# A change to a kernel

A Trainium2 kernel in raw Bass. Each change is traced through the code before it is run; then its result is given, and at the end why.

## The kernel

This version passes the check below. Parts that the changes do not touch are left out, as marked.

~~~python
from contextlib import ExitStack
import itertools
import math
import numpy as np
import concourse.bass as bass
from concourse import mybir
F32 = mybir.dt.float32
I32 = mybir.dt.int32
F32R = mybir.dt.float32r
ALU = mybir.AluOpType
ACT = mybir.ActivationFunctionType
AX = mybir.AxisListType
# ... lines 13 to 18 left out
class Scope:
# ... lines 20 to 23 left out
    def sb(self, name, shape, dtype=F32):
        return self.stack.enter_context(self.nc.sbuf_tensor(f"{self.prefix}_{name}", shape, dtype))
    def sem(self, name):
        handle = Scope.semaphores.enter_context(self.nc.semaphore(f"{self.prefix}_{name}"))
# ... lines 28 to 31 left out
class Steps:
    def __init__(self, eng, sem, base=0, per=None):
        self.eng, self.sem, self.base, self.per, self.n = eng, sem, base, per, 0
# ... lines 35 to 37 left out
    def wait(self):
        self.eng.wait_ge(self.sem, self.base + self.n)
    def link(self, instruction):
        self.did(instruction)
        self.wait()
    def end(self):
        assert self.per is None or self.n == self.per, (self.n, self.per)
def alone(eng, sem, value, passed):
    eng.wait_ge(sem, value)
# ... lines 47 to 51 left out
HERE, AHEAD, OLD = "new", "ahead", "old"
def wait(eng, sem, value):
    if not isinstance(value, int) or value > 0:
        eng.wait_ge(sem, value)
def wait_alone(eng, sem, value, passed):
    if not isinstance(value, int) or value > 0:
        alone(eng, sem, value, passed)
# ... lines 59 to 65 left out
def units(b, lag, new, old, count=16):
# ... lines 67 to 78 left out
def normalise(nc, norm, x_all, xnT_all, ident, psum, loads, loaded):
    with ExitStack() as stack:
        run = norm.runs
        norm.runs += 1
# ... lines 83 to 92 left out
        variance_ready, std_ready = norm.variance_ready, norm.std_ready
        normalised, transposed, copied = norm.normalised, norm.transposed, norm.copied
        block = stack.enter_context(nc.Block())
        @block.sync
        def _(sp):
# ... lines 98 to 100 left out
        def _(dve):
            step = Steps(dve, norm.own, run * (TILES + 3))
# ... lines 103 to 105 left out
            step.wait()
# ... lines 107 to 119 left out
        def _(pe):
# ... lines 121 to 128 left out
        def _(act):
            act.wait_ge(variance_ready, run + 1)
            act.activation(std[:], mean_var[:, :, 1], ACT.Sqrt, bias=eps[:, 0:1]).then_inc(std_ready, 1)
            with act.Fori(0, B) as b:
                for t in range(TT):
                    act.wait_ge(transposed[t], b0 + b + 1)
                    act.activation(xnT_all[:, bass.ds(b, 1), :, t * P:(t + 1) * P], psT[:, t, 0:CC, :],
                                   ACT.Copy).then_inc(copied[t], 1)
BR, NH, DH = 4, 16, 16
PAIRS_OF_HEADS, QUADS, SLOTS = NH // 2, NH // 4, 3
PAIR_RING = 4
COLS = T + P
VCOLS = 32
# ... lines 142 to 162 stand in the diff
    place = i if when == HERE else 4 + i if kind == "k" else 6 + i
    return b * ROTATED + 6 + place
def quad_at(b, at, new, old):
    if at >= 0:
        return (at, b * QUADS + at) if new else None
    return (QUADS + at, b * QUADS + at) if old else None
def attention0(nc, norm, x_all, xnT_all, ident, psum, a):
    with ExitStack() as stack:
# ... lines 171 to 192 left out
        v1 = s.sb("v1", [P, TT, NH, VCOLS])
        e = s.sb("e", [P, SLOTS, 1024])
        w = s.sb("w", [P, PAIR_RING, 2, BR, COLS])
        sumT = s.sb("sumT", [P, 2, BR * T])
        ctx = s.sb("ctx", [P, BR * TT, NH, DH + 1])
        total = s.sb("total", [P, BR * TT, NH])
# ... lines 199 to 206 stand in the diff
        rot_made, v_taken, norm_taken, turn_taken, out_taken = (
            s.sem(n) for n in ("rot_made", "v_taken", "norm_taken", "turn_taken", "out_taken"))
        rotated, ksq_ready, ln_k, knorm_ready, knormed, kheads_ready = (
            s.sem(n) for n in ("rotated", "ksq_ready", "ln_k", "knorm_ready", "knormed", "kheads_ready"))
        scored, exp_done, ln_done, capped, silu_done, weights_done, summed, sums_taken = (
            s.sem(n) for n in ("scored", "exp_done", "ln_done", "capped", "silu_done", "weights_done", "summed",
                               "sums_taken"))
        regrouped, regroup_taken = s.sem("regrouped"), s.sem("regroup_taken")
# ... lines 215 to 225 left out
        normalise(nc, norm, x_all, xnT_all, ident, psum, loads, loaded)
        block = stack.enter_context(nc.Block())
        @block.sync
        def _(sp):
# ... lines 230 to 233 left out
        def _(pe):
            pe.wait_ge(loaded, 16 * len(loads))
            def score_slot(bb, step, x):
                n, g = bb * PAIRS_OF_HEADS + step, step // 4
                if x == 0 and step % 4 == 0:
                    pe.wait_ge(kheads_ready, bb * 2 + g + 1)
                    pe.wait_ge(rotated, bb * ROTATED + 6 + 4 * g)
                if not isinstance(n, int) or n > 0:
                    pe.wait_ge(capped, (n - 1) * SLOTS + x + 1)
# ... lines 243 to 251 left out
                else:
                    for h in range(2):
                        pe.matmul(psum[:, 4 + h, :], kT_half[rows[h], step % 2, g, P:T], qT[rows[h], g, :, P:T],
                                  start=True, stop=False)
                    for h in range(2):
# ... lines 257 to 272 stand in the diff
                ins.then_inc(summed, 1)
# ... lines 274 to 289 stand in the diff
                        for v, weights in enumerate((wk, wks) if kind == "k" else (wq, wqs)):
                            for c in range(CC):
# ... lines 292 to 298 stand in the diff
                            for c in range(CC):
# ... lines 300 to 319 stand in the diff
                        for k in range(4):
                            lo = 8 * (4 * (i % 2) + k)
# ... lines 322 to 350 stand in the diff
            act.preload_act_table_set("natural_log_exp_and_others")
            act.wait_ge(consts, 1)
# ... lines 353 to 362 stand in the diff
                        if new:
                            act.wait_ge(scored, n + 1)
# ... lines 365 to 373 stand in the diff
                            act.activation(ksq[:], ksq[:], ACT.Exp, scale=-0.5, bias=ln_quarter[:, 0:1]).then_inc(knorm_ready, 1)
                        quad = quad_at(b, step // 2 - 1, new, old) if (step % 2, x) == (0, 0) else None
                        if quad:
                            k, n = quad
                            act.wait_ge(capped, (n * 2 + 2) * SLOTS)
                            for pair in range(2):
# ... lines 380 to 386 stand in the diff
            pool.wait_ge(consts, 1)
            def head_rows(g):
                for odd in range(2):
# ... lines 390 to 392 left out
            def body(b, new, ahead, old):
                exists = {HERE: new, AHEAD: ahead, OLD: old}
                per_batch = PAIRS_OF_HEADS * SLOTS
                for step, x in itertools.product(range(PAIRS_OF_HEADS), range(EVEN_POINTS)):
                    if new and (step, x) == (0, 0):
# ... lines 398 to 404 stand in the diff
                            r = rotations(b, kind, i, when)
                            out = kT[:, i, :] if kind == "k" else qT[:, g, i, :]
                            alone(pool, rot_made, r + 1, passed)
                            if kind == "k":
                                wait_alone(pool, kheads_ready, b * 2 + 2, passed)
                            else:
                                wait_alone(pool, scored, (b * 2 + (1 if when == AHEAD else 0)) * per_batch // 2, passed)
# ... lines 412 to 418 left out
                        if kind == "regroup" and i % 2:
                            bb = b if when == HERE else b - 1
# ... lines 421 to 423 left out
                            alone(pool, regroup_taken, bb * REGROUPS + i + 1, passed)
# ... lines 425 to 432 left out
                            alone(pool, inverted, n4 + 1, passed)
                            for t in range(TT):
                                inv = total[:].rearrange("p (r t) h -> p r t h", t=TT)[:, :, t, heads]
# ... lines 436 to 442 stand in the diff
                        alone(pool, knormed, b + 2, passed)
                        head_rows(0)
                    if old and (step, x) == (5, 0):
# ... lines 446 to 449 left out
        def _(dve):
# ... lines 451 to 454 left out
            step.did(dve.memset(v1[:, :, :, DH + 1:VCOLS], 0.0))
# ... lines 456 to 459 left out
            step.did(dve.tensor_scalar(sinks_eps[:], by_head, 1e-6 * SILU_SCALE, None, ALU.add))
            step.did(dve.tensor_tensor(vnull[:], vnull[:], by_head.unsqueeze(3).to_broadcast([P, BR, NH, DH]), ALU.mult))
            step.link(dve.tensor_tensor(bo[:, 0:2, :], bo[:, 0:2, :], bo[:, 2:4, :], ALU.add))
# ... lines 463 to 470 stand in the diff
                    ps = spare.rearrange("p (v t) -> p v t", v=2)
                    dve.wait_ge(projected, r + 1)
                    wait(dve, rotated, r - 1)
# ... lines 474 to 476 left out
                    ins.then_inc(rot_made, 1)
                elif kind == "v":
                    dve.wait_ge(v_done, bb + 1)
                    wait(dve, summed, b * QUADS * 2)
                    for t in range(TT):
                        ins = dve.tensor_tensor(v1[:, t, :, 0:DH], spare[:, t * D:(t + 1) * D].rearrange("p (h d) -> p h d", d=DH),
                                                bv[:].rearrange("p (h d) -> p h d", d=DH), ALU.add)
                    ins.then_inc(v_taken, 1)
                elif kind == "norm":
                    dve.wait_ge(norm_done, bb + 1)
                    dve.tensor_scalar(ksq[:].rearrange("p g t -> p (g t)"), spare, 1e-6, None, ALU.max).then_inc(norm_taken, 1)
                elif kind == "regroup":
                    bb = b if when == HERE else b - 1
                    q4 = i // 2
                    heads = slice(4 * q4, 4 * q4 + 4)
                    dve.wait_ge(regrouped, bb * REGROUPS + i + 1)
                    wait(dve, null_added, bb * 4)
                    dve.tensor_copy(ctx[:, 4 * (i % 2):4 * (i % 2) + 4, heads, :],
                                    spare.rearrange("p (a h d) -> p a h d", a=4, h=4)[:, :, :, 0:DH + 1])\
                       .then_inc(regroup_taken, 1)
                    if i % 2:
                        n4 = bb * 4 + q4
                        dve.wait_ge(regroup_taken, bb * REGROUPS + i + 1)
                        wait(dve, ctx_ready, bb * 4)
# ... lines 501 to 508 left out
                elif kind == "out":
                    dve.wait_ge(out_done, b)
                    dve.wait_ge(x_biased, b)
# ... lines 512 to 523 stand in the diff
                dve.wait_ge(silu_done, n * 4 + head + 1)
                for r in range(BR):
                    part = w[:, (2 * k + pair) % PAIR_RING, h, r, :]
                    col = r * NH + 4 * k + pair + 2 * h
                    ins = dve.scalar_tensor_tensor(part, part, sinks[:, col:col + 1], part, ALU.is_ge, ALU.mult)
                if head == 3:
                    ins.then_inc(weights_done, 1)
            def cap(b, step, x):
                n = (b * PAIRS_OF_HEADS + step) * SLOTS + x
                if x == 0 and step % 2 == 0:
                    wait(dve, summed, (b * QUADS + step // 2 - 1) * 2)
# ... lines 535 to 542 left out
                    by_branch = lambda z: z.rearrange("p (n t) -> p n t", n=2 * BR)
                    ins = dve.scalar_tensor_tensor(wu[:, :, :, T:COLS].rearrange("p h r t -> p (h r) t"),
                                                   by_branch(e[:, x, :]), CAP, by_branch(psS[x]), ALU.min, ALU.max)
                ins.then_inc(capped, 1)
# ... lines 547 to 564 stand in the diff
HEADS_IN_CHUNK = P // (D // XH)
def linear_attention(nc, norm, x_all, xnT_all, ident, psum, a):
    with ExitStack() as stack:
        s = Scope(nc, stack, "x0")
# ... lines 569 to 589 left out
        q_turned, qT_ready, out_ready, out_taken = (s.sem(n) for n in ("q_turned", "qT_ready", "out_ready", "out_taken"))
# ... lines 591 to 595 left out
        normalise(nc, norm, x_all, xnT_all, ident, psum, loads, loaded)
        block = stack.enter_context(nc.Block())
        @block.sync
        def _(sp):
# ... lines 600 to 605 left out
        def _(pe):
            pe.wait_ge(loaded, 16 * len(loads))
            with pe.Fori(0, B) as b:
                pe.wait_ge(x_here, b * 16 + 16)
                pe.wait_ge(ctx_here, b * 16 + 16)
                pe.wait_ge(out_taken, b)
# ... lines 612 to 636 left out
        def _(act):
# ... lines 638 to 643 left out
            with act.Fori(0, B) as b:
# ... lines 645 to 656 left out
                act.activation(qT[:], psum[:, 4, :].rearrange("p (c t) -> p c t", c=CC), ACT.Copy).then_inc(qT_ready, 1)
        @block.vector
        def _(dve):
# ... lines 660 to 666 left out
            with dve.Fori(0, B) as b:
                step = Steps(dve, own_dve, b * 9, 9)
                step.wait()
                dve.wait_ge(out_taken, b)
# ... lines 671 to 712 left out
                dve.tensor_tensor(x_b, x_b, o[:], ALU.add).then_inc(out_taken, 1)
                step.end()
def scores_softmax_value_order(units):
    for u in range(units + 2):
        if u < units:
            yield "scores", u
        if 1 <= u <= units:
            yield "turn", u - 1
# ... lines 721 to 745 left out
SW_BEFORE = {0: [("qk", 4, HERE, 5), ("gate", 0, AHEAD, 6)],
             1: [("qk", 5, HERE, 5), ("mix", 1, HERE, 7), ("mix", 2, HERE, 6)],
             2: [("qk", 6, HERE, 5), ("spread", 0, HERE, 6)],
             3: [("regather", 0, OLD, 7), ("regather", 1, OLD, 5), ("regather", 2, OLD, 6)],
             4: [("u", 0, OLD, 6), ("spread", 2, HERE, 7)],
             5: [("u", 1, OLD, 6), ("spread", 3, HERE, 7)],
             6: [("out", 0, OLD, 6), ("pv", 1, AHEAD, 7)],
             7: [("qk", 2, AHEAD, 5), ("qk", 3, AHEAD, 6)]}
SW_BETWEEN = {0: [("mix", 0, HERE, 7)],
              1: [("mix", 3, HERE, 7)],
              2: [("spread", 1, HERE, 7), ("pv", 0, AHEAD, 6)],
              3: [("regather", 3, OLD, 7), ("qk", 7, HERE, 5)],
              4: [("qk", 0, AHEAD, 5)],
              5: [("qk", 1, AHEAD, 5)]}
def last_in_banks(new, ahead, old):
    exists = {HERE: new, AHEAD: ahead, OLD: old}
    last = {}
    for p in range(SPAIRS):
        for kind, i, when, bank in SW_BEFORE.get(p, []) + SW_BETWEEN.get(p, []):
            if exists[when]:
                last[bank] = kind, i, when
# ... lines 767 to 781 left out
def switch_attention(nc, norm, x_all, xnT_all, ident, psum, a, ended):
    with ExitStack() as stack:
# ... lines 784 to 793 left out
        normalise(nc, norm, x_all, xnT_all, ident, psum, loads, loaded)
# ... lines 795 to 817 left out
        qk_ready, qk_taken, mixed, mixed_taken, spread, v_taken = (
            s.sem(n) for n in ("qk_ready", "qk_taken", "mixed", "mixed_taken", "spread", "v_taken"))
        scored, max_ready, exp_done, inverted, scaled, turned, turned_taken, summed, attn_taken = (
            s.sem(n) for n in ("scored", "max_ready", "exp_done", "inverted", "scaled", "turned", "turned_taken",
                               "summed", "attn_taken"))
        regathered, regather_taken, u_ready, uT_taken, out_ready, out_taken = (
            s.sem(n) for n in ("regathered", "regather_taken", "u_ready", "uT_taken", "out_ready", "out_taken"))
# ... lines 825 to 827 left out
        batch_of = {HERE: 0, AHEAD: 1, OLD: -1}
        READS = 16 * (GROUP + 1)
        @block.sync
        def _(sp):
            sp.dma_start(xnT[:], xnT_all[:, 0]).then_inc(x_here, 16)
            def body(b, more):
                rows = bass.ds(b * T, T)
                sp.wait_ge(chosen, b + 1)
                wait(sp, mixed, b * MIXES)
# ... lines 837 to 849 left out
                wait(sp, u_ready, b * TT)
# ... lines 851 to 858 left out
        def _(pool):
# ... lines 860 to 863 left out
            def body(b, new, ahead, old):
# ... lines 865 to 876 left out
        def _(pe):
            pe.wait_ge(loaded, 16 * len(loads))
            taken = {"qk": (qk_taken, QK_ITEMS), "gate": (gates_taken, 1), "pv": (pv_taken, TT), "mix": (mixed_taken, MIXES),
                     "spread": (v_taken, SPREADS), "regather": (regather_taken, REGATHERS), "u": (uT_taken, TT),
                     "out": (out_taken, 1)}
            free = {}
            def beside_pair(b, kind, i, when, bank):
                bb = b + batch_of[when]
                if bank in free:
                    pe.wait_ge(*free[bank])
                sem, per = taken[kind]
                free[bank] = sem, bb * per + i + 1
# ... lines 889 to 946 left out
            def body(b, new, ahead, old):
                exists = {HERE: new, AHEAD: ahead, OLD: old}
                free.clear()
                if new or old:
                    before = (False, True, False) if not old else (True, new, not ahead)
                    for bank, (kind, i, when) in last_in_banks(*before).items():
                        sem, per = taken[kind]
                        free[bank] = sem, (b - 1 + batch_of[when]) * per + i + 1
                turning, valuing = list(units(b, 2, new, old, SPAIRS)), list(units(b, 3, new, old, SPAIRS))
                for p in range(SPAIRS):
                    n = b * SPAIRS + p
                    if new:
                        if p % 2 == 0:
                            pe.wait_ge(qk_taken, b * QK_ITEMS + p + 2)
                        wait(pe, exp_done, n)
# ... lines 962 to 970 left out
                    if turning[p]:
                        k, n = turning[p]
                        pe.wait_ge(scaled, n + 1)
                        wait(pe, turned_taken, n)
# ... lines 975 to 984 left out
                    if valuing[p]:
                        k, n = valuing[p]
                        if k % 2 == 0:
                            pe.wait_ge(v_taken, (b if p >= 3 else b - 1) * SPREADS + k // 2 + 1)
                        pe.wait_ge(turned_taken, n + 1)
                        wait(pe, attn_taken, n)
# ... lines 991 to 994 left out
                        ins.then_inc(summed, 1)
            over_batches(pe, body)
        @block.scalar
        def _(act):
            def body(b, new, ahead, old):
                exists = {HERE: new, AHEAD: ahead, OLD: old}
                turning = list(units(b, 2, new, old, SPAIRS))
                for p in range(SPAIRS):
                    n = b * SPAIRS + p
                    def take(kind, i, when, bank):
                        bb = b + batch_of[when]
                        if kind == "qk":
                            act.wait_ge(qk_ready, bb * QK_ITEMS + i + 1)
                            m = i // 2
                            act.activation((qT, kT)[i % 2][:, 2 * m:2 * m + 2, :],
                                           psum[:, bank, :].rearrange("p (j t) -> p j t", j=2),
                                           ACT.Copy, scale=(SDH ** -0.5 if i % 2 == 0 else 1.0)).then_inc(qk_taken, 1)
                        elif kind == "pv":
                            act.wait_ge(pv_ready, bb * TT + i + 1)
                            wait(act, stored, bb * 48)
                            act.activation(pv[:, i, :], psum[:, bank, :], ACT.Copy).then_inc(pv_taken, 1)
                    if new:
                        act.wait_ge(max_ready, n + 1)
                        wait(act, turned, n + 1 - WRING)
# ... lines 1019 to 1026 left out
                    if ahead and p == 1:
                        act.wait_ge(gates_taken, b + 2)
                        wait(act, chosen, b + 1)
                        act.activation(sig[:], gate[:].rearrange("p g e -> p (g e)").rearrange("p (t n) -> p t n", t=TT)[:, :, 0:SG],
                                       ACT.Exp, scale=-1.0).then_inc(sig_ready, 1)
                    if turning[p]:
                        k, n = turning[p]
                        act.wait_ge(turned, n + 1)
                        wait(act, summed, n - 1)
                        act.activation(turned_w[:, k % 2].rearrange("p h j t -> p h (j t)"), psum[:, T0:T0 + 2, :],
                                       ACT.Copy).then_inc(turned_taken, 1)
# ... lines 1038 to 1042 left out
        def _(dve):
            dve.wait_ge(loaded, 16 * len(loads))
            STEPS = TOP2_STEPS + 2
            def body(b, new, ahead, old):
                exists = {HERE: new, AHEAD: ahead, OLD: old}
                inverting, finishing = list(units(b, 1, new, old, SPAIRS)), list(units(b, 3, new, old, SPAIRS))
                choose = Steps(dve, own_gates, (b + 1) * STEPS, STEPS)
                def take(kind, i, when, bank):
                    bb = b + batch_of[when]
                    here = psum[:, bank, :]
                    if kind == "gate":
                        dve.wait_ge(gated, bb + 1)
                        wait(dve, sig_ready, bb)
# ... lines 1056 to 1061 left out
                    elif kind == "spread":
                        dve.wait_ge(spread, bb * SPREADS + i + 1)
                        dve.tensor_copy(v[:, :, 4 * i:4 * i + 4, :].rearrange("p t h d -> p h t d"),
                                        here.rearrange("p (h t d) -> p h t d", h=4, t=TT)).then_inc(v_taken, 1)
# ... lines 1066 to 1073 left out
                    elif kind == "out":
                        dve.wait_ge(out_ready, bb + 1)
                        x_b = x_all[:, bass.ds(bb * TT, TT), :]
                        dve.tensor_tensor(x_b, here.rearrange("p (t d) -> p t d", t=TT), x_b, ALU.add).then_inc(out_taken, 1)
                for p in range(SPAIRS):
# ... lines 1079 to 1095 left out
                    if ahead and p == 3:
# ... lines 1097 to 1100 left out
                        wait(dve, stored, (b + 1) * 48)
# ... lines 1102 to 1109 left out
                    if finishing[p]:
                        k, n = finishing[p]
                        dve.wait_ge(summed, n + 1)
# ... lines 1113 to 1127 left out
def take_turned_output(act, psum, oT, turned, turned_taken, b):
    for n in range(4):
        act.wait_ge(turned, b * 4 + n + 1)
        act.activation(oT[:, n // 2, 4 * (n % 2):4 * (n % 2) + 4, :], psum[:, n, :].rearrange("p (k n) -> p k n", n=P),
                       ACT.Copy).then_inc(turned_taken, 1)
# ... lines 1133 to 1136 left out
def attention1(nc, norm, x_all, xnT_all, ident, psum, a):
    with ExitStack() as stack:
# ... lines 1139 to 1157 left out
        summed, head_taken, own = s.sem("summed"), s.sem("head_taken"), s.sem("own")
        o_turned, o_turned_taken, out_ready, out_taken = (
            s.sem(n) for n in ("o_turned", "o_turned_taken", "out_ready", "out_taken"))
# ... lines 1161 to 1173 left out
        def _(sp):
# ... lines 1175 to 1178 left out
        def _(pe):
# ... lines 1180 to 1196 left out
            with pe.Fori(0, B) as b:
                S0 = b * U
                pe.wait_ge(x_here, b * 16 + 16)
                pe.wait_ge(out_taken, b)
# ... lines 1201 to 1209 left out
                for what, k in scores_softmax_value_order(U):
# ... lines 1211 to 1230 left out
                    else:
# ... lines 1232 to 1238 left out
                        ins.then_inc(summed, 1)
# ... lines 1240 to 1245 left out
        def _(act):
            for n in [*range(KP), *range(KP, len(parts), 2)]:
                act.wait_ge(kv_ready, n + 1)
                act.activation(part_of(kT[0] if n < KP else v, n), psum[:, n % 8, :], ACT.Copy).then_inc(kv_act, 1)
            with act.Fori(0, B) as b:
                S0 = b * U
                for m in range(AH // 2):
                    act.wait_ge(q_ready, b * 4 + m + 1)
                    act.activation(qT[0][:, 2 * m:2 * m + 2, :], psum[:, 6 + m % 2, :].rearrange("p (j t) -> p j t", j=2),
                                   ACT.Copy, scale=SHARPEN * AD ** -0.5).then_inc(q_high, 1)
# ... lines 1256 to 1261 left out
                def take_half(k):
                    act.wait_ge(turned, 2 * (S0 + k) + 2)
                    if k >= 2:
                        act.wait_ge(summed, S0 + k - 1)
                    act.activation(turned_w[:, k % 2, HALF:KEYS], psum[:, 5, :], ACT.Copy).then_inc(half_taken[1], 1)
# ... lines 1267 to 1273 left out
        def _(dve):
# ... lines 1275 to 1281 left out
            with dve.Fori(0, B) as b:
                step = Steps(dve, own, b * (U + 1), U + 1)
                S0 = b * U
                dve.wait_ge(out_taken, b)
# ... lines 1286 to 1296 left out
                def take_half(k):
                    dve.wait_ge(turned, 2 * (S0 + k) + 1)
                    if k >= 2:
                        dve.wait_ge(summed, S0 + k - 1)
                    dve.tensor_copy(turned_w[:, k % 2, 0:HALF], psum[:, 4, :]).then_inc(half_taken[0], 1)
                def take_head(k):
# ... lines 1303 to 1305 left out
                    dve.wait_ge(summed, S0 + k + 1)
# ... lines 1307 to 1317 left out
                step.wait()
                dve.wait_ge(out_ready, b + 1)
                dve.tensor_tensor(x_b, psum[:, 4, :].rearrange("p (t d) -> p t d", t=TT), x_b, ALU.add).then_inc(out_taken, 1)
# ... lines 1321 to 1328 left out
def cross_attention1(nc, norm, x_all, xnT_all, ident, psum, a):
    with ExitStack() as stack:
# ... lines 1331 to 1347 left out
        qk_ready, qk_high, qk_taken, v_ready, v_taken = (
            s.sem(n) for n in ("qk_ready", "qk_high", "qk_taken", "v_ready", "v_taken"))
        scored, maxed, max_ready, exp_done, inverted, scaled, turned, turned_taken, summed, oT_ready = (
            s.sem(n) for n in ("scored", "maxed", "max_ready", "exp_done", "inverted", "scaled", "turned",
                               "turned_taken", "summed", "oT_ready"))
        x_biased, out_ready, out_taken, pool_passed = (
            s.sem(n) for n in ("x_biased", "out_ready", "out_taken", "pool_passed"))
# ... lines 1355 to 1366 left out
        def _(sp):
# ... lines 1368 to 1372 left out
        def _(pe):
            pe.wait_ge(loaded, 16 * len(loads))
            def beside_pair(b, kind, i, when, new, ahead, old):
                bb = b + batch_of[when]
                if kind == "qk":
                    wait(pe, qk_taken, bb * QK + i - 1)
                    if i == 2 and old:
                        wait(pe, out_taken, b * OUT)
                    if i == 3 and new:
                        wait(pe, v_taken, b * V + 4)
# ... lines 1383 to 1389 left out
                elif kind == "v":
                    t, half = i % 2, i // 2
                    if i == 0:
                        pe.wait_ge(ctx_here, bb * 16 + 16)
                        wait(pe, v_taken, bb * V - 1)
                    elif i == 1:
                        pe.wait_ge(v_taken, bb * V + 1)
                    elif i == 2:
                        pe.wait_ge(v_taken, bb * V + 2)
                        if old:
                            pe.wait_ge(out_taken, (bb - 1) * OUT + 1)
                    else:
                        pe.wait_ge(qk_taken, (bb + 1) * QK + 2 if ahead else B * QK)
# ... lines 1403 to 1406 left out
                else:
                    if i == 0:
                        pe.wait_ge(oT_ready, bb * PAIRS + PAIRS)
                        pe.wait_ge(v_taken, b * V + 2 if new else B * V)
                    else:
                        pe.wait_ge(qk_taken, (b + 1) * QK + 1 if ahead else B * QK)
# ... lines 1413 to 1416 left out
            def body(b, new, ahead, old):
                exists = {HERE: new, AHEAD: ahead, OLD: old}
                turning, valuing = list(units(b, 2, new, old, PAIRS)), list(units(b, 3, new, old, PAIRS))
                for p in range(PAIRS):
                    n = b * PAIRS + p
                    if new:
                        if p % 2 == 0:
                            pe.wait_ge(qk_taken, b * QK + p + 2)
                        wait(pe, maxed, n)
# ... lines 1426 to 1460 left out
        def _(act):
            def body(b, new, ahead, old):
                exists = {HERE: new, AHEAD: ahead, OLD: old}
# ... lines 1464 to 1489 left out
        def _(pool):
# ... lines 1491 to 1508 left out
        def _(dve):
# ... lines 1510 to 1513 left out
            def body(b, new, ahead, old):
                exists = {HERE: new, AHEAD: ahead, OLD: old}
# ... lines 1516 to 1560 left out
def experts(nc, norm, x_all, xnT_all, ident, psum, a):
    with ExitStack() as stack:
# ... lines 1563 to 1574 left out
        half = lambda n: tuple(w[:, n * KH // 2:(n + 1) * KH // 2, :] for w in out_pairs[1])
# ... lines 1576 to 1601 left out
        NR = NE // 2 + 1
        @block.sync
        def _(sp):
# ... lines 1605 to 1610 left out
        def _(pe):
            pe.wait_ge(loaded, 16 * len(loads))
            with pe.Fori(0, B) as b:
# ... lines 1614 to 1620 left out
                for n in range(NHID):
                    j = n % KH
                    w = hid_pairs[n // KH]
                    bank = psum[:, 4 + n % 3, :]
# ... lines 1625 to 1653 left out
        def _(act):
# ... lines 1655 to 1676 left out
        def _(dve):
# ... lines 1678 to 1681 left out
            with dve.Fori(0, B) as b:
# ... lines 1683 to 1728 left out
                for t in range(TT):
                    R0 = (b * TT + t) * NR
                    x_t = x_all[:, bass.ds(b * TT + t, 1), :].rearrange("p a d -> p (a d)")
                    for r in range(NR):
                        bank = psum[:, (t * NR + r) % 4, :]
# ... lines 1734 to 1749 left out
def build(nc, inputs, out):
    with ExitStack() as stack:
# ... lines 1752 to 1756 left out
        psum = stack.enter_context(nc.psum_tensor("psum", [P, 8, 512], F32))
        x_loaded, stored = s.sem("x_loaded"), s.sem("stored")
        norm = Norm(Scope(nc, stack, "ln"))
        with nc.Block() as block:
            @block.sync
            def _(sp):
# ... lines 1763 to 1780 left out
        with nc.Block() as block:
            @block.sync
            def _(sp):
# ... lines 1784 to 1796 left out
    half = DH // 2
# ... lines 1798 to 1839 left out
def kernel(**inputs):
# ... lines 1841 to 1844 left out
    for name, value in _layouts({k: np.asarray(v) for k, v in inputs.items()}).items():
        value = np.ascontiguousarray(value)
# ... lines 1847 to 1851 left out
~~~

## The check

Each version is built for the chip and then run in the instruction-level simulator with its race detector on. The run must end, and the outputs must be finite and agree with the reference within bounds. A version can fail by a data race, a semaphore race, a deadlock, NaN or inf, wrong values, a read of memory that it has not written, or a refusal by the build. The simulator fills memory that was never written with NaN and refuses most reads of bytes that still belong to an earlier tile.

## Change 1, to the kernel above

~~~diff
--- before.py
+++ after.py
@@ -142,21 +142,21 @@
 SILU_SCALE = math.pi / math.sqrt(3.0)
 CAP = 44.0
 FUTURE = -1e30
-EVEN_POINTS, ODD_POINTS = 7, 3
-SENT = {(0, 0): ("q", 0, HERE), (0, 1): ("q", 1, HERE), (0, 2): ("q", 2, HERE), (0, 3): ("q", 3, HERE),
-        (0, 4): ("regroup", 4, OLD), (0, 5): ("regroup", 5, OLD), (0, 6): ("k", 0, AHEAD), (1, 1): ("k", 1, AHEAD),
-        (2, 0): ("v", 0, HERE), (2, 1): ("regroup", 6, OLD), (2, 2): ("regroup", 7, OLD), (2, 3): ("norm", 0, AHEAD),
-        (2, 4): ("q", 0, AHEAD), (2, 5): ("q", 1, AHEAD), (4, 0): ("q", 2, AHEAD), (4, 1): ("q", 3, AHEAD),
-        (4, 2): ("turn", 0, OLD), (4, 5): ("turn", 1, OLD), (4, 6): ("turn", 2, OLD), (5, 0): ("turn", 3, OLD),
-        (6, 0): ("out", 0, OLD), (6, 4): ("regroup", 0, HERE), (6, 5): ("regroup", 1, HERE), (6, 6): ("regroup", 2, HERE),
-        (7, 1): ("regroup", 3, HERE)}
-TAKEN = {(0, 1): ("q", 0, HERE), (0, 2): ("q", 1, HERE), (0, 3): ("q", 2, HERE), (0, 4): ("q", 3, HERE),
-         (0, 5): ("regroup", 4, OLD), (0, 6): ("regroup", 5, OLD), (1, 0): ("k", 0, AHEAD), (1, 2): ("k", 1, AHEAD),
-         (2, 1): ("v", 0, HERE), (2, 2): ("regroup", 6, OLD), (2, 3): ("regroup", 7, OLD), (2, 4): ("norm", 0, AHEAD),
-         (2, 5): ("q", 0, AHEAD), (2, 6): ("q", 1, AHEAD), (4, 1): ("q", 2, AHEAD), (4, 2): ("q", 3, AHEAD),
-         (6, 4): ("out", 0, OLD), (6, 5): ("regroup", 0, HERE), (6, 6): ("regroup", 1, HERE), (7, 0): ("regroup", 2, HERE),
-         (7, 2): ("regroup", 3, HERE)}
-TURNS_TAKEN = {(4, 1): 0, (4, 2): 1, (5, 0): 2, (5, 1): 3}
+SENT = {0: [("regroup", 3, OLD, 7), ("q", 0, HERE, 6), ("q", 1, HERE, 7), ("q", 2, HERE, 6), ("q", 3, HERE, 7)],
+        2: [("k", 0, AHEAD, 6), ("k", 1, AHEAD, 7), ("v", 0, HERE, 6), ("regroup", 6, OLD, 7)],
+        4: [("turn", 0, OLD, 6), ("turn", 1, OLD, 7), ("turn", 2, OLD, 6), ("turn", 3, OLD, 7), ("regroup", 0, HERE, 6)],
+        6: [("out", 0, OLD, 6), ("regroup", 1, HERE, 7), ("q", 2, AHEAD, 6)]}
+SENT_LATE = {0: ("regroup", 4, OLD, 6), 1: ("regroup", 5, OLD, 7), 2: ("regroup", 7, OLD, 6), 3: ("norm", 0, AHEAD, 7),
+             4: ("q", 0, AHEAD, 7), 5: ("q", 1, AHEAD, 6), 6: ("q", 3, AHEAD, 7), 7: ("regroup", 2, HERE, 6)}
+SUM_BANKS = {1: (7, 6), 3: (7, 6), 5: (6, 7), 7: (6, 7)}
+EVEN_POINTS, ODD_POINTS = 6, 3
+TAKEN = {(0, 0): ("regroup", 2, OLD, 6), (0, 1): ("regroup", 3, OLD, 7), (0, 2): ("q", 0, HERE, 6), (0, 3): ("q", 1, HERE, 7),
+         (0, 4): ("q", 2, HERE, 6), (0, 5): ("q", 3, HERE, 7), (1, 0): ("regroup", 4, OLD, 6),
+         (2, 0): ("regroup", 5, OLD, 7), (2, 1): ("k", 0, AHEAD, 6), (2, 2): ("k", 1, AHEAD, 7), (2, 3): ("v", 0, HERE, 6),
+         (2, 4): ("regroup", 6, OLD, 7), (3, 0): ("regroup", 7, OLD, 6),
+         (4, 0): ("norm", 0, AHEAD, 7), (4, 4): ("regroup", 0, HERE, 6), (5, 0): ("q", 0, AHEAD, 7),
+         (6, 0): ("q", 1, AHEAD, 6), (6, 3): ("out", 0, OLD, 6), (6, 4): ("regroup", 1, HERE, 7), (6, 5): ("q", 2, AHEAD, 6),
+         (7, 0): ("q", 3, AHEAD, 7)}
 REGROUPS = 8
 ROTATED = 2 + 2 * BR
 def rotations(b, kind, i, when):
@@ -199,8 +199,6 @@
         ctxn = s.sb("ctxn", [P, TT, BR * NH, DH])
         ctxT = s.sb("ctxT", [P, TT, 8, P])
         psS = [psum[:, 2 * x:2 * x + 2, :].rearrange("p k n -> p (k n)") for x in range(SLOTS)]
-        psO = psum[:, 6, :]
-        spare = psum[:, 7, :]
         loaded, v_x_here = s.sem("loaded"), s.sem("v_x_here")
         projected, v_done, norm_done, turn_done, out_done = (
             s.sem(n) for n in ("projected", "v_done", "norm_done", "turn_done", "out_done"))
@@ -257,16 +255,19 @@
                         ins = pe.matmul(psum[:, 4 + h, :].rearrange("p (r t) -> p r t", r=BR), ident_r[:],
                                         future[:].unsqueeze(1).to_broadcast([P, BR, P]), start=False, stop=True)
                 ins.then_inc(scored, 1)
-            def sum_half(b, quad, half):
+            free = {}
+            def sum_half(b, quad, half, bank):
                 k, n = quad
                 if k == 0 and half == 0:
                     pe.wait_ge(v_taken, b + 1)
                 pe.wait_ge(weights_done, n + 1)
-                wait(pe, sums_taken, 2 * n + half)
+                if bank in free:
+                    pe.wait_ge(*free[bank])
+                free[bank] = sums_taken, 2 * n + half + 1
                 for tile in range(TT):
                     for h4 in range(4):
                         branches = w[:, (2 * k + h4 % 2) % PAIR_RING, h4 // 2, 2 * half:2 * half + 2, :]
-                        out = psO[VCOLS * h4:VCOLS * h4 + VCOLS, :].rearrange("p (r t) -> p r t", r=2)
+                        out = psum[VCOLS * h4:VCOLS * h4 + VCOLS, bank, :].rearrange("p (r t) -> p r t", r=2)
                         cols, to = (slice(0, T), out) if tile == 0 else (slice(T, COLS), out[:, :, P:T])
                         ins = pe.matmul(to, v1[:, tile, 4 * k + h4, :], branches[:, :, cols], start=(tile == 0),
                                         stop=(tile == TT - 1))
@@ -274,16 +275,20 @@
             def body(b, new, ahead, old):
                 exists = {HERE: new, AHEAD: ahead, OLD: old}
                 of = {HERE: b, AHEAD: b + 1, OLD: b - 1}
-                spare_free = []
-                if new and not old:
-                    spare_free = [(rot_made, b * ROTATED + 6)]
-                elif old:
-                    spare_free = [(regroup_taken, (b - 1) * REGROUPS + 4)]
-                def pass_through_spare(kind, i, when):
-                    nonlocal spare_free
+                free.clear()
+                if old:
+                    free.update({6: (regroup_taken, (b - 1) * REGROUPS + 3), 7: (sums_taken, ((b - 1) * QUADS + 2) * 2 + 2)})
+                elif new:
+                    free.update({6: (rot_made, b * ROTATED + 5), 7: (rot_made, b * ROTATED + 6)})
+                def send(kind, i, when, bank):
                     bb = of[when]
-                    for sem, value in spare_free:
-                        wait(pe, sem, value)
+                    spare = psum[:, bank, :]
+                    if bank in free:
+                        pe.wait_ge(*free[bank])
+                    free[bank] = {"q": (rot_made, rotations(b, kind, i, when) + 1), "k": (rot_made, rotations(b, kind, i, when) + 1),
+                                  "v": (v_taken, bb + 1), "norm": (norm_taken, bb + 1),
+                                  "regroup": (regroup_taken, bb * REGROUPS + i + 1), "turn": (turn_taken, bb * 4 + i + 1),
+                                  "out": (out_taken, bb + 1)}[kind]
                     if kind in "qk":
                         g = 0 if when == AHEAD else 1
                         lo = i * P if kind == "k" else (2 * i + g) * P
@@ -292,7 +297,6 @@
                                 ins = pe.matmul(spare[:, v * T:(v + 1) * T], weights[:, c, lo:lo + P],
                                                 xnT_all[:, bass.ds(bb, 1), c, :], start=(c == 0), stop=(c == CC - 1))
                         ins.then_inc(projected, 1)
-                        spare_free = [(rot_made, rotations(b, kind, i, when) + 1)]
                     elif kind == "v":
                         pe.wait_ge(v_x_here, bb * 16 + 16)
                         for t in range(TT):
@@ -300,20 +304,17 @@
                                 ins = pe.matmul(spare[:, t * D:(t + 1) * D], xnT[:, c, t * P:(t + 1) * P], wv[:, c, :],
                                                 start=(c == 0), stop=(c == CC - 1))
                         ins.then_inc(v_done, 1)
-                        spare_free = [(v_taken, bb + 1)]
                     elif kind == "norm":
                         pe.wait_ge(ksq_ready, bb + 1)
                         for g in range(CC):
                             ins = pe.matmul(spare[:, g * T:(g + 1) * T], same_head[:], ksq[:, g, :], start=True, stop=True)
                         ins.then_inc(norm_done, 1)
-                        spare_free = [(norm_taken, bb + 1)]
                     elif kind == "regroup":
                         pe.wait_ge(sums_taken, (bb * QUADS + i // 2) * 2 + i % 2 + 1)
                         for k in range(4):
                             lo = i % 2 * 512 + k * P
                             ins = pe.transpose(spare[:, k * P:(k + 1) * P], sumT[:, i // 2 % 2, lo:lo + P], ident[:])
                         ins.then_inc(regrouped, 1)
-                        spare_free = [(regroup_taken, bb * REGROUPS + i + 1)]
                     elif kind == "turn":
                         if i == 0:
                             pe.wait_ge(ctx_ready, bb * 4 + 4)
@@ -322,29 +323,25 @@
                             ins = pe.transpose(spare[:, k * P:(k + 1) * P],
                                                ctxn[:, i // 2, lo:lo + 8, :].rearrange("p h d -> p (h d)"), ident[:])
                         ins.then_inc(turn_done, 1)
-                        spare_free = [(turn_taken, bb * 4 + i + 1)]
                     else:
                         for t in range(TT):
                             for k in range(8):
                                 ins = pe.matmul(spare[:, t * D:(t + 1) * D], ctxT[:, t, k, :], wo[:, k, :],
                                                 start=(k == 0), stop=(k == 7))
                         ins.then_inc(out_done, 1)
-                        spare_free = [(out_taken, bb + 1)]
                 for step in range(PAIRS_OF_HEADS):
                     quad = quad_at(b, (step - 3) // 2, new, old) if step % 2 else None
-                    for point in range(ODD_POINTS if step % 2 else EVEN_POINTS):
-                        if step % 2:
-                            x = point
-                            if quad and point < 2:
-                                sum_half(b, quad, point)
-                        else:
-                            x = {0: 0, 5: 1, 6: 2}.get(point)
-                        if x is not None and step < PAIRS_OF_HEADS - 1 and new:
+                    for x in range(SLOTS):
+                        if x < 2 and quad:
+                            sum_half(b, quad, x, SUM_BANKS[step][x])
+                        if step < PAIRS_OF_HEADS - 1 and new:
                             score_slot(b, step + 1, x)
-                        elif x is not None and step == PAIRS_OF_HEADS - 1 and ahead:
+                        elif step == PAIRS_OF_HEADS - 1 and ahead:
                             score_slot(b + 1, 0, x)
-                        if (step, point) in SENT and exists[SENT[step, point][2]]:
-                            pass_through_spare(*SENT[step, point])
+                        items = SENT.get(step, []) if x == 0 else [SENT_LATE[step]] if x == 1 else []
+                        for kind, i, when, bank in items:
+                            if exists[when]:
+                                send(kind, i, when, bank)
             over_batches(pe, body)
         @block.scalar
         def _(act):
@@ -353,10 +350,19 @@
             def body(b, new, ahead, old):
                 exists = {HERE: new, AHEAD: ahead, OLD: old}
                 def take_turned(i):
+                    spare = psum[:, 6 + i % 2, :]
                     act.wait_ge(turn_done, (b - 1) * 4 + i + 1)
                     wait(act, out_done, b - 1)
                     act.activation(ctxT[:, i // 2, 4 * (i % 2):4 * (i % 2) + 4, :],
                                    spare.rearrange("p (k n) -> p k n", k=4), ACT.Copy).then_inc(turn_taken, 1)
+                def take_sums(quad, half):
+                    if quad:
+                        k, n = quad
+                        act.wait_ge(summed, 2 * n + half + 1)
+                        if half == 0:
+                            wait(act, regrouped, (n - 1) * 2)
+                        act.activation(sumT[:, k % 2, half * 512:(half + 1) * 512], psum[:, SUM_BANKS[(2 * k + 3) % 8][half], :],
+                                       ACT.Copy).then_inc(sums_taken, 1)
                 for step in range(PAIRS_OF_HEADS):
                     for x in range(SLOTS):
                         n = (b * PAIRS_OF_HEADS + step) * SLOTS + x
@@ -365,9 +371,12 @@
                             act.activation(e[:, x, :], psS[x], ACT.Exp).then_inc(exp_done, 1)
                             act.wait_ge(exp_done, n + 1)
                             act.activation(e[:, x, :], e[:, x, :], ACT.Ln, bias=1.0).then_inc(ln_done, 1)
-                        if old and (step, x) in TURNS_TAKEN:
-                            take_turned(TURNS_TAKEN[step, x])
-                        if ahead and (step, x) == (3, 0):
+                        if step % 2 == 0 and x == 0:
+                            take_sums(quad_at(b, step // 2 - 2, new, old), 1)
+                        if old and (step, x) == (4, 1):
+                            take_turned(2)
+                            take_turned(3)
+                        if ahead and (step, x) == (4, 2):
                             act.wait_ge(norm_taken, b + 2)
                             act.activation(ksq[:], ksq[:], ACT.Ln).then_inc(ln_k, 1)
                             act.wait_ge(ln_k, b + 2)
@@ -380,7 +389,13 @@
                                 for h in range(2):
                                     wu = w[:, (2 * k + pair) % PAIR_RING, h].rearrange("p r t -> p (r t)")
                                     act.activation(wu, wu, ACT.Silu, scale=SILU_SCALE).then_inc(silu_done, 1)
+                        if old and (step, x) == (4, 0):
+                            take_turned(0)
+                            take_turned(1)
+                        if quad:
                             act.preload_act_table_set("natural_log_exp_and_others")
+                        if step % 2 and x == 2:
+                            take_sums(quad_at(b, (step - 3) // 2, new, old), 0)
             over_batches(act, body)
         @block.gpsimd
         def _(pool):
@@ -398,7 +413,7 @@
                         wait_alone(pool, scored, b * per_batch, passed)
                         alone(pool, knormed, b + 1, passed)
                         head_rows(1)
-                    kind, i, when = TAKEN.get((step, x), ("none", 0, HERE))
+                    kind, i, when, _ = TAKEN.get((step, x), ("none", 0, HERE, 0))
                     if exists[when]:
                         if kind in "qk":
                             g = 0 if when == AHEAD else 1
@@ -436,7 +451,7 @@
                                 ins = pool.tensor_tensor(c4[:, t, :, heads, :], c4[:, t, :, heads, :],
                                                          inv.unsqueeze(3).to_broadcast([P, BR, 4, DH]), ALU.mult)
                             ins.then_inc(ctx_ready, 1)
-                    if ahead and (step, x) == (3, 0):
+                    if ahead and (step, x) == (4, 5):
                         alone(pool, knorm_ready, b + 2, passed)
                         pool.tensor_tensor(kT[:], kT[:], ksq[:], ALU.mult).then_inc(knormed, 1)
                         wait_alone(pool, scored, (b * 2 + 1) * per_batch // 2, passed)
@@ -463,8 +478,9 @@
             step.link(dve.tensor_tensor(bo[:, 0, :], bo[:, 0, :], bo[:, 1, :], ALU.add))
             dve.tensor_scalar(bo[:, 0, :], bo[:, 0, :], 1.0 / BR, None, ALU.mult).then_inc(consts, 1)
             dve.wait_ge(consts, 1)
-            def take_from_spare(b, kind, i, when):
+            def take_from_spare(b, kind, i, when, bank):
                 bb = b + 1 if when == AHEAD else b
+                spare = psum[:, bank, :]
                 if kind in "qk":
                     r = rotations(b, kind, i, when)
                     bias, col = (bk, i) if kind == "k" else (bq, 2 * i + (0 if when == AHEAD else 1))
@@ -512,12 +528,6 @@
                     x_b = x_all[:, bass.ds((b - 1) * TT, TT), :]
                     dve.scalar_tensor_tensor(x_b, spare.rearrange("p (t d) -> p t d", t=TT), 1.0 / BR, x_b,
                                              ALU.mult, ALU.add).then_inc(out_taken, 1)
-            def take_sums(quad, half):
-                k, n = quad
-                dve.wait_ge(summed, 2 * n + half + 1)
-                if half == 0:
-                    wait(dve, regrouped, (n - 1) * 2)
-                dve.tensor_copy(sumT[:, k % 2, half * 512:(half + 1) * 512], psO).then_inc(sums_taken, 1)
             def threshold(quad, head):
                 k, n = quad
                 pair, h = head // 2, head % 2
@@ -547,18 +557,17 @@
             def body(b, new, ahead, old):
                 exists = {HERE: new, AHEAD: ahead, OLD: old}
                 for step in range(PAIRS_OF_HEADS):
-                    summed_quad = quad_at(b, (step - 3) // 2, new, old) if step % 2 else None
                     silu_quad = quad_at(b, step // 2 - 1, new, old) if step % 2 == 0 else None
                     for point in range(ODD_POINTS if step % 2 else EVEN_POINTS):
-                        x = point if step % 2 else {0: 0, 5: 1, 6: 2}.get(point)
+                        x = point if step % 2 else {0: 0, 4: 1, 5: 2}.get(point)
                         if x is not None and new:
                             cap(b, step, x)
-                        if silu_quad and 1 <= point <= 4:
+                        if silu_quad and 1 <= point <= 3:
                             threshold(silu_quad, point - 1)
-                        if summed_quad and point < 2:
-                            take_sums(summed_quad, point)
                         if (step, point) in TAKEN and exists[TAKEN[step, point][2]]:
                             take_from_spare(b, *TAKEN[step, point])
+                    if silu_quad:
+                        threshold(silu_quad, 3)
             over_batches(dve, body)
 FOCUS_EPS = 1e-6
 XH = 16
~~~

### Trace

1. Hunks in diff order.
   - Tables: `SENT`, `SENT_LATE`, `SUM_BANKS` and `TAKEN` now carry a PSUM bank, 6 or 7. `EVEN_POINTS` goes from 7 to 6. `TURNS_TAKEN` is removed.
   - Setup: `psO` (bank 6) and `spare` (bank 7) are removed.
   - PE `sum_half`: takes a bank, and `free[bank]` replaces the `sums_taken` wait.
   - PE `send`: `free[bank]` replaces the single chain `spare_free`.
   - PE loop: a batch of sends after slot 0, one late send after slot 1.
   - ACT: gains `take_sums`. Turns move to (4,0) and (4,1), and the norm's Ln to (4,2).
   - Pool: the table unpack changes, and the knorm work moves to (4,5).
   - DVE: `take_from_spare` gets a bank, `take_sums` leaves, and the fourth `threshold` moves to the step's end.

2. Do sender and taker agree on banks?
   - PE order on bank 6 in a full body: q0, q2, regroup 4, sum of quad 3 half 1, k0, v, regroup 7, sum of quad 0 half 1, turn 0, turn 2, regroup 0, sum of quad 1 half 0, q1 ahead, out, q2 ahead, sum of quad 2 half 0, regroup 2.
   - PE order on bank 7: regroup 3, q1, q3, quad 3 half 0, regroup 5, k1, regroup 6, quad 0 half 0, norm, turn 1, turn 3, q0 ahead, quad 1 half 1, regroup 1, q3 ahead, quad 2 half 1.
   - Every `TAKEN` entry names the same bank, and `6 + i % 2` matches the turns. `SUM_BANKS[(2 * k + 3) % 8]` gives step 1 for k=3 and steps 3, 5, 7 for k=0, 1, 2, which are the steps that sum them. Scores use banks 0 to 5 only.

3. Are the values carried across bodies right?
   - The last user of bank 6 is regroup 2, count `(b - 1) * REGROUPS + 3`. The last of bank 7 is quad 2 half 1, count `((b - 1) * QUADS + 2) * 2 + 2`. Both match.
   - For a first body without `old`, the preceding ahead-only part ends with q2 on 6 and q3 on 7. `rotations` gives 10b+4 and 10b+5, so the counts are 10b+5 and 10b+6, as written.

4. Is `sumT` safe with ACT as writer?
   - ACT takes half 0 at an odd step, x=2, and half 1 at the next even step, x=0, so the `sums_taken` order holds.
   - Reuse of a slot waits for `regrouped` at (n-1)*2. For k=3 (step 1) that is 8(b-1)+4, regroup 3 of the old batch, sent in step 0. For k=0 it is 8(b-1)+6, regroup 5, sent in step 1. For k=2 it is 8b+2, regroup 1, sent in step 6. All are issued before they are needed.
   - The Trainium skill lets ScalarE read PSUM, so the copy is legal.

5. Is there a cycle of waits at step 0?
   - After `score_slot(b,1,0)` PE waits for bank 7, which ACT releases at (0,0) after an exp whose scores came in the previous step 7.
   - Regroup 3 then meets DVE at (0,1). q0 needs regroup 2 taken, which DVE does at (0,0) after `cap`. The q's follow at points 2 to 5.
   - DVE's caps at points 4 and 5 need scores of step 0, already sent in the previous step 7. No cycle shows.

6. Is there a cycle at step 4?
   - Turn 0 needs quad 0 half 1 taken (ACT (4,0), before the Silu). Turn 1 needs `norm_taken` (DVE (4,0), after the cap of slot 0). Turns 2 and 3 need turns 0 and 1 taken (end of ACT (4,0)).
   - ACT's Silu there needs caps through step 3, already issued. ACT (4,1) needs scores sent in PE step 3.
   - Regroup 0 meets DVE at (4,4), after cap (4,1), whose Ln precedes turns 2 and 3 on ACT.
   - At step 7, score group 0 of the next batch needs q3 ahead rotated. DVE takes it at (7,0), after scores sent in step 6. This closes too.

7. The removed chain made each send wait for the consumer of the previous send. Which send relied on that for data rather than for its bank?
   - `norm` has `ksq_ready`, `v` has `v_x_here`, `regroup` has `sums_taken`, and turn 0 has `ctx_ready`.
   - `out` has none: its branch goes straight to `pe.matmul(spare[...], ctxT[:, t, k, :], wo[:, k, :], ...)`. Formerly the chain held `(turn_taken, bb * 4 + i + 1)` of turn 3 when `out` came up, so all four ctxT pieces were written.

8. What now orders `out` after turn 3?
   - Turn 3 lies on bank 7, `out` on bank 6.
   - Full body: the late `q0` ahead on bank 7 in step 4 waits `turn_taken` bb*4+4, so `out` in step 6 is covered.
   - Body with `new` and `old` but no `ahead`: q0 is skipped, but in step 5 `sum_half(..., 7)` of quad 1 half 1 waits `free[7]`, again bb*4+4. Covered.

9. Draining body, where only `old` holds: it handles the last batch's OLD items, since `turn` and `out` are always OLD, at `b - 1`.
   - `quad_at(b, at>=0, ...)` returns None without `new`, so steps 3, 5 and 7 sum nothing. `score_slot` does not run. In step 4 regroup 0 (HERE) and q0 (AHEAD) are skipped, in step 5 q1 is skipped.
   - PE therefore issues turn 0 (6), turn 1 (7), turn 2 (6), turn 3 (7), then `out` (6).
   - Turn 2 left `free[6]` at turn_taken 4(B-1)+3. Turn 3 waited only 4(B-1)+2. `out` waits 4(B-1)+3, which is turn 2's copy.
   - Count 4(B-1)+4 is never waited for on PE before `out`.

10. Does that leave a conflict?
    - ACT's copy for i=3 writes `ctxT[:, 1, 4:8, :]`, after `turn_done` of turn 3.
    - `out` at t=1, k=4..7 reads exactly those bytes on TensorE.
    - The Trainium skill calls the engines independent processors ordered only by semaphores, so nothing orders this write and read. The `wait(act, out_done, b - 1)` in `take_turned` concerns the previous batch's `out` and does not help.
    - Turns 0 to 2 are covered by count 4(B-1)+3.

11. Could an unseen line close it? The `out` branch and the body of `send` are shown whole. `over_batches` itself is left out, but the last batch's `out` can only be sent with `old` at b=B, where no new batch exists.

12. Remaining places, briefly. The `quad` preload now follows the turns' Copy at (4,0), and Copy is in every set. The fourth `threshold` at step end precedes the sum in the next step. Pool's (4,5) still exists with six points.

13. Weighing: banks, counts and cycles close. The missing order between ACT's turn 3 copy and the `out` matmuls in the last body does not, on any schedule. The forecast is that the race detector reports a write and read of `ctxT` that nothing orders.

Verdict before the run: it fails with a data race (chance of passing: 5 in 100).

### Result

The version failed with a data race.

~~~text
RaceCondition: Single-core race (core 0)
READ(a0_ctxT) without proper synchronization with prior op WRITE(a0_ctxT) which is Activation instruction #641, but this READ is only synchronized with Activation instructions through #640.
Prior Instruction I-2143 : ACT Activation wait:S[a0_out_done]>=7 out=[dt.float32@a0_ctxT_set+1536:[[2048, 128], [1, 512]]] in=[dt.float32@psum_set+3584:[[4096, 128], [1, 512]], 0, 1, 0] func=ActivationFunctionType.Copy  update:S[a0_turn_taken]++1
Current Instruction I-1523 :  PE Matmult out=[dt.float32@psum_set+3328:[[4096, 128], [1, 256]]] in=[dt.float32@a0_wo_set+1024:[[2048, 128], [1, 256]], dt.float32@a0_ctxT_set+1536:[[2048, 128], [1, 128]]] start_tensor_calc=False stop_tensor_calc=False tile_size=(128, 128) tile_position=(0, 0) 
~~~

## Trying a fix

Steps 7 to 10 already found this fault. The read at `a0_ctxT` +1536 is t=1, k=4; ACT #641 writes there from bank 7 (+3584), turn 3's copy. Order through #640 is turn 2's count. The `out` branch must itself wait for turn 3's count.

~~~diff
--- before.py
+++ after.py
@@ -325,4 +325,5 @@
                         ins.then_inc(turn_done, 1)
                     else:
+                        pe.wait_ge(turn_taken, bb * 4 + 4)
                         for t in range(TT):
                             for k in range(8):
~~~

`out` now waits for all four `turn_taken` increments of its batch in every body, whatever stands on bank 7. No cycle follows: ACT's turn copies need `turn_done`, which PE sends earlier, and only the previous batch's `out_done`. Where q0 or a sum already waited for this count, the wait is redundant. The run had reached the last body, with `out_done` at 7, so a second, hidden fault is the smaller risk. Chance of passing: 92 in 100.

The patched version passed the check.

The run confirms that the added wait orders `out` after turn 3's copy and that no deadlock or second fault follows in the simulator; the patched version was not run on a chip. The patch cures the fault and keeps the split over two banks. In bodies with `new`, the wait repeats an order already there.

## Why change 1 failed

A semaphore orders two engines only up to the count that was waited for, and a wait on a bank's last user covers data that came through another bank only where that count or an earlier order reaches it: turn 2's count on bank 6 covers turn 1's copy from bank 7, and not turn 3's. The first half is the Trainium skill's overview of independent engines; the second is read from `free` and the order of the `take_turned` calls. Before the change, `spare_free` ran through every turn.

A chip is exposed too: nothing holds TensorE until ScalarE's copy lands. Twelve `out` matmuls precede the first such read, so a stale read depends on timing; not run.

The trace in hindsight. The forecast was right. Steps 7 to 10 decided it.

Recounted with b = 8: turn 3 waits for 30, `out` waits for 31, and 32 is needed. The bank orders in step 2, the carried counts in step 3, the `regrouped` counts in step 4 and the two covered cases in step 8 also recount correctly.

Step 11 leaned on `over_batches`, which is left out. The message's wait for 7 on `a0_out_done` gives b = 8, which fits the draining body, though `B` is not printed. Step 8 is what rules out the bodies with `new`. The patched version's pass settles, in the simulator, the deadlock doubts of steps 5 and 6.

To carry over. When one shared buffer's wait chain is split, list for each consumer which data waits that chain carried by accident. Then recheck them in every body that skips items, such as the draining one, where the skipped items no longer supply the wait.
